# A change to a kernel

A Trainium2 kernel in Tile for eight cores. Each change is traced through the code before it is run; then its result is given, and at the end why.

## The inputs

From the reference program:

~~~python
kernel_name = 'mk_decoder_postln_d1_seqx_r4_93de76'
~~~

The reference program's inputs, by name, type and shape, before any split over the cores:

~~~text
x: bfloat16 [8, 256, 512]
ctx_2048: bfloat16 [8, 256, 512]
L0_attn_Wq: bfloat16 [512, 512]
L0_attn_Wk: bfloat16 [512, 512]
L0_attn_Wv: bfloat16 [512, 512]
L0_attn_Wo: bfloat16 [512, 512]
L0_attn_Wdown: bfloat16 [32, 32]
L0_attn_Wup: bfloat16 [32, 32]
L0_xattn_decay: bfloat16 [1, 16, 1]
L0_ffn_gate_cp: bfloat16 [8134]
L0_ffn_up_cp: bfloat16 [8134]
L0_ffn_down_cp: bfloat16 [8134]
~~~

## The kernel

This version passes the check below.

~~~python
import numpy as np
import ml_dtypes
import concourse.bass as bass
from concourse import mybir
BF = mybir.dt.bfloat16
F32 = mybir.dt.float32
AF = mybir.ActivationFunctionType
OP = mybir.AluOpType
AX = mybir.AxisListType
GROUPS = [list(range(8))]
NC_PTS = 8134
N_W = 1 << 20
STEP = (NC_PTS - 1) / (N_W - 1)
EPS = 1e-5
SC = 2.0 ** -30
RCLAMP = 1e24 * SC
VMAX = float(np.finfo(np.float32).max) / 512 * SC * SC
PAD = 16 + 3 * NC_PTS + 16
def input_shard_spec():
    return {
        "x": (("core_a", "core_b", "hbm"), None, None),
        "ctx_2048": (("core_a", "core_b", "hbm"), None, None),
        "L0_attn_Wq": (("core_a", "core_b"), "hbm"),
        "L0_attn_Wk": (("core_a", "core_b"), "hbm"),
        "L0_attn_Wv": (("core_a", "core_b"), "hbm"),
        "L0_attn_Wo": (("core_a", "core_b"), "hbm"),
    }
def _catmull(f):
    return np.stack([
        0.5 * (-f + 2 * f * f - f ** 3),
        0.5 * (2 - 5 * f * f + 3 * f ** 3),
        0.5 * (f + 4 * f * f - 3 * f ** 3),
        0.5 * (-f * f + f ** 3),
    ])
def _base(r):
    return 1016 * r + (5 * r) // 8 - 2
def _spline_tables():
    p = np.arange(128.0)
    s = (p - 63.5) / 64
    basis = np.stack([s ** 0, s, 2 * s ** 2 - 1, 4 * s ** 3 - 3 * s])
    pinv = np.linalg.pinv(basis.T)
    q = np.arange(8192)
    t0 = 128 * q * STEP
    i0 = np.minimum(np.floor(t0).astype(int), NC_PTS - 2)
    d = t0 - i0
    u = d[None, :] + STEP * p[:, None]
    c0 = np.einsum("kp,jpq->jkq", pinv, _catmull(u))
    c1 = np.einsum("kp,jpq->jkq", pinv, _catmull(u - 1))
    seg0 = np.zeros((5, 4, 8192))
    seg1 = np.zeros((5, 4, 8192))
    seg0[:4] = c0
    seg1[1:] = c1
    high = u >= 1
    first = (d + STEP * 64 < 1) | (i0 >= NC_PTS - 2)
    high[:, i0 >= NC_PTS - 2] = False
    a = np.where(first, seg0, seg1)
    b = np.where(first, seg1 - seg0, seg0 - seg1)
    mask = np.where(first[None], high, ~high)
    table = np.zeros((8, 2, 2, 4, 8, 512), np.float32)
    for r in range(8):
        for half in range(2):
            qq = 1024 * r + 512 * half + np.arange(512)
            t = np.arange(512)
            start = _base(r) + 127 * (4 * half + t // 128) + t % 128
            for o in range(5):
                c = i0[qq] - 1 + o
                live = (np.abs(a[o][:, qq]).sum(0) + np.abs(b[o][:, qq]).sum(0)) > 0
                c = np.clip(c, 0, NC_PTS - 1)
                j = c - start
                assert np.all((j[live] >= 0) & (j[live] < 8)), (r, half, o)
                for kind, co in ((0, a), (1, b)):
                    for k in range(4):
                        tt = t[live]
                        np.add.at(table[r, half, kind, k], (j[live], tt), co[o, k, qq][live])
    table = table.reshape(8, 128, 512)
    lhs = np.zeros((2, 2, 4, 8, 128), np.float32)
    lhs[:] = basis[None, None, :, None, :]
    lhs = lhs.reshape(128, 128).astype(ml_dtypes.bfloat16)
    mask = mask.astype(np.float32).reshape(128, 8, 1024).transpose(1, 0, 2)
    return table.astype(ml_dtypes.bfloat16), lhs, np.ascontiguousarray(mask).astype(np.uint8)
def kernel(tc, ins, outs):
    nc = tc.nc
    PE, DVE, ACT, POOL, SP = nc.tensor, nc.vector, nc.scalar, nc.gpsimd, nc.sync
    x_d = ins["x"]
    ctx_d = ins["ctx_2048"]
    out = outs[0]
    table, basis, mask = _spline_tables()
    bf = ml_dtypes.bfloat16
    tab_d = nc.inline_tensor(table, name="spl_table")
    mask_d = nc.inline_tensor(mask, name="spl_mask")
    cst = np.zeros((128, 580), np.float32)
    cst[:, :128] = np.eye(128)
    cst[:, 128:132] = np.kron(np.eye(4), np.ones((32, 1)))
    kind = np.arange(128)[:, None] // 32 % 2
    cst[:, 324:452] = basis.astype(np.float32) * (kind == 0)
    cst[:, 452:580] = basis.astype(np.float32) * (kind == 1)
    cst[:8, 132:196] = np.tile(np.eye(8), (1, 8))
    cst[:4, 196:324] = np.kron(np.eye(4), np.ones((1, 32)))
    cst_d = nc.inline_tensor(cst.astype(bf), name="consts")
    pad_d = nc.dram_tensor("cp_pad", [PAD], BF)
    scale = float(1.0 / np.sqrt(32.0))
    from contextlib import ExitStack
    with ExitStack() as top:
        sb = top.enter_context(tc.tile_pool(name="sb", bufs=1))
        psS = top.enter_context(tc.tile_pool(name="psS", bufs=3, space=bass.MemoryType.PSUM))
        psA = top.enter_context(tc.tile_pool(name="psA", bufs=2, space=bass.MemoryType.PSUM))
        def bank(shape, dt=F32):
            return psA.tile(shape, dt, name="a", tag="a")
        def two_banks(shape):
            return psS.tile(shape, F32, name="s", tag="s")
        def evac(eng, o, i):
            if eng is ACT:
                ACT.copy(out=o, in_=i)
            else:
                eng.tensor_copy(out=o, in_=i)
        allQK = sb.tile([128, 8, 2, 2, 128], BF, name="allQK")
        allVO = sb.tile([128, 8, 2, 2, 128], BF, name="allVO")
        allGU = [sb.tile([128, 8, 2, 4, 128], BF, name=f"allGU{h}") for h in range(2)]
        allD = sb.tile([128, 8, 1024], BF, name="allD")
        every = [sb.tile([128, 8, 512], BF, name=f"every{t}") for t in range(2)]
        cc = top.enter_context(tc.collective(
            replica_groups=GROUPS, sems=7,
            shared_outs=[allQK[:], allVO[:], allGU[0][:], allGU[1][:], allD[:], every[0][:], every[1][:]]))
        top.enter_context(tc.manual_schedule())
        wqk = sb.tile([128, 2, 256], BF, name="wqk")
        wvo = sb.tile([128, 2, 256], BF, name="wvo")
        c_sb = sb.tile([128, 580], BF, name="c_sb")
        wds = sb.tile([128, 32], BF, name="wds")
        wus = sb.tile([128, 32], BF, name="wus")
        x_sb = sb.tile([128, 2, 512], BF, name="x_sb")
        ctx_sb = sb.tile([128, 2, 512], BF, name="ctx_sb")
        spl_l = (c_sb[:, 324:452], c_sb[:, 452:580])
        dec = sb.tile([4, 4], BF, name="dec")
        cps = [ins[n] for n in ("L0_ffn_gate_cp", "L0_ffn_up_cp", "L0_ffn_down_cp")]
        ident = c_sb[:, 0:128]
        def stacked(w):
            return bass.AP(w.tensor, w.offset, [[0, 4], [32, 32], [1, 32]])
        wd_d, wu_d = ins["L0_attn_Wdown"], ins["L0_attn_Wup"]
        edges = bass.AP(pad_d[:].tensor, 0, [[PAD - 16, 2], [1, 16]])
        POOL.dma_start(out=edges, in_=bass.AP(cps[0][:].tensor, 0, [[0, 2], [1, 16]]))
        tab = sb.tile([128, 512], BF, name="tab")
        msk = sb.tile([128, 1024], mybir.dt.uint8, name="msk")
        cpw = sb.tile([8, 3, 1024], BF, name="cpw")
        def windows(eng, p, m):
            src0 = pad_d[bass.ds(p * 1016 + (p * 5) // 8 + (14 + m * NC_PTS), 1)]
            eng.dma_start(out=cpw[:, m, :].rearrange("j (b s) -> j b s", b=8),
                          in_=bass.AP(src0.tensor, src0.offset, [[1, 8], [127, 8], [1, 128]]))
        def pad_copy(eng, m):
            eng.dma_start(out=pad_d[16 + m * NC_PTS:16 + (m + 1) * NC_PTS], in_=cps[m][:])
        pad_copy(SP, 0)
        ACT.dma_start(out=wds[:], in_=stacked(wd_d[:, :]))
        SP.dma_start(out=wqk[:, 0], in_=ins["L0_attn_Wq"][:, :])
        pad_copy(ACT, 1)
        SP.dma_start(out=wqk[:, 1], in_=ins["L0_attn_Wk"][:, :])
        pad_copy(ACT, 2)
        ACT.dma_start(out=c_sb[:], in_=cst_d[:])
        ACT.dma_start(out=x_sb[:], in_=x_d[0].rearrange("(t p) d -> p t d", p=128))
        pid_sp = SP.partition_id()
        windows(SP, pid_sp, 0)
        windows(SP, pid_sp, 1)
        SP.dma_start(out=wvo[:, 0], in_=ins["L0_attn_Wv"][:, :])
        SP.dma_start(out=wvo[:, 1], in_=ins["L0_attn_Wo"][:, :])
        SP.dma_start(out=ctx_sb[:], in_=ctx_d[0].rearrange("(t p) d -> p t d", p=128))
        with nc.allow_non_contiguous_dma(reason="16 elements"):
            SP.dma_start(out=dec[:], in_=ins["L0_xattn_decay"].rearrange("a (c h) b -> h (a c b)", h=4))
        windows(SP, pid_sp, 2)
        pid = POOL.partition_id()
        POOL.dma_start(out=tab[:], in_=tab_d[bass.ds(pid, 1), :, :].rearrange("a p t -> (a p) t"))
        POOL.dma_start(out=msk[:], in_=mask_d[bass.ds(pid, 1), :, :].rearrange("a p t -> (a p) t"))
        mhalf = sb.tile([128, 1], F32, name="mhalf")
        junk = sb.tile([128, 2], F32, name="junk")
        DVE.memset(mhalf[:], -0.5)
        ACT.activation(out=junk[:, 0:1], in_=mhalf[:], func=AF.Exp)
        ones = sb.tile([128, 128], BF, name="ones")
        DVE.memset(ones[:], 1.0)
        zeros = sb.tile([128, 512], BF, name="zeros")
        DVE.memset(zeros[:], 0.0)
        bdq = sb.tile([128, 128], BF, name="bdq")
        bdu = sb.tile([128, 128], BF, name="bdu")
        DVE.memset(bdq[:], 0.0)
        DVE.memset(bdu[:], 0.0)
        def warm(n, psum, cols=512):
            for _ in range(n):
                PE.matmul(psum, lhsT=ones[:], rhs=zeros[:, 0:cols], start=True, stop=True)
        negm = sb.tile([128, 2, 4, 128], BF, name="negm")
        DVE.memset(negm[:], 0.0)
        v_aug = sb.tile([128, 2, 16, 33], BF, name="v_aug")
        DVE.memset(v_aug[:, :, :, 32:33], 1.0)
        def block_diag(o, src):
            for b in range(4):
                DVE.tensor_copy(out=o[32 * b:32 * b + 32, 32 * b:32 * b + 32], in_=src[32 * b:32 * b + 32, :])
        def fold(w, rhs, dst, eng):
            pw = bank([128, 2, 2, 128])
            for c in range(2):
                for i in range(2):
                    PE.matmul(pw[:, c, i], lhsT=w[:, i, 128 * c:128 * c + 128], rhs=rhs[i], start=True, stop=True)
            evac(eng, dst[:], pw[:])
        warm_tile = two_banks([128, 2, 512])
        warm(4, warm_tile[:, 0])
        block_diag(bdq, wds)
        mineQK = sb.tile([128, 2, 2, 128], BF, name="mineQK")
        fold(wqk, (bdq[:], bdq[:]), mineQK, DVE)
        cc.remote_dma_broadcast_einops(allQK[:], mineQK[:], remote_sem=cc.sems[0], repeat="R p c i o -> S p R c i o")
        cc.wait_inc(cc.sems[0], 16, acquire=[allQK[:]])
        POOL.dma_start(out=wus[:], in_=stacked(wu_d[:, :]))
        mineVO = sb.tile([128, 2, 2, 128], BF, name="mineVO")
        bdv = sb.tile([128, 128], BF, name="bdv")
        bdqT = sb.tile([128, 128], BF, name="bdqT")
        def up_1():
            pt = bank([128, 128], BF)
            PE.transpose(pt[:], bdq[:], ident)
            ACT.copy(out=bdqT[:], in_=pt[:])
        def up_2():
            block_diag(bdu, wus)
            pt = bank([128, 128])
            PE.matmul(pt[:], lhsT=bdqT[:], rhs=bdu[:], start=True, stop=True)
            ACT.copy(out=bdv[:], in_=pt[:])
        def send_vo():
            fold(wvo, (bdv[:], ident), mineVO, ACT)
            cc.remote_dma_broadcast_einops(allVO[:], mineVO[:], remote_sem=cc.sems[1], repeat="R p c i o -> S p R c i o")
            cc.wait_inc(cc.sems[1], 16, acquire=[allVO[:]])
        def across(W, c, i):
            return W[:].rearrange("p (oc h) c i o -> p oc h c i o", h=2)[:, :, c // 2, c % 2, i]
        mineGU = sb.tile([128, 2, 2, 4, 128], BF, name="mineGU")
        mineD = sb.tile([128, 16, 64], BF, name="mineD")
        rep = c_sb[0:8, 132:196]
        prods = {}
        def spline_in(m):
            prods[m] = sb.tile([128, 512], BF, name="prod", bufs=3)
            pr = bank([128, 512])
            for h in range(2):
                PE.matmul(pr[64 * h:64 * h + 64], lhsT=rep, rhs=cpw[:, m, 512 * h:512 * h + 512], start=True, stop=True,
                          tile_position=(0, 64 * h), skip_group_check=True)
            DVE.tensor_tensor(out=prods[m][:], in0=pr[:], in1=tab[:], op=OP.mult)
        ABs = {}
        def spline_1(m, half):
            AB = ABs[m, half] = two_banks([128, 2, 512])
            for kind in range(2):
                lo = 64 * half
                PE.matmul(AB[:, kind], lhsT=spl_l[kind][lo:lo + 64, :], rhs=prods[m][lo:lo + 64, :], start=True, stop=(kind == 1))
        def spline_2(m, half):
            AB = ABs[m, half]
            tmp = sb.tile([128, 512], BF, name="spl_tmp", bufs=3)
            DVE.tensor_tensor(out=tmp[:], in0=AB[:, 1], in1=msk[:, 512 * half:512 * half + 512], op=OP.mult)
            PE.matmul(AB[:, 0], lhsT=ident, rhs=tmp[:], start=False, stop=True)
            ACT.copy(out=mineGU[:, half, m], in_=AB[:, 0].rearrange("p (i c) -> p c i", c=4))
        def down_1(k):
            half, lo = k // 2, 256 * (k % 2)
            AB = ABs[2, k] = bank([128, 2, 256])
            for kind in (1, 0):
                row = 64 * half
                PE.matmul(AB[:, kind], lhsT=spl_l[kind][row:row + 64, :], rhs=prods[2][row:row + 64, lo:lo + 256],
                          start=True, stop=(kind == 1))
        def down_2(k):
            AB = ABs[2, k]
            tmp = sb.tile([128, 256], BF, name="spl_tmp", bufs=3)
            DVE.tensor_tensor(out=tmp[:], in0=AB[:, 1], in1=msk[:, 256 * k:256 * k + 256], op=OP.mult)
            PE.matmul(AB[:, 0], lhsT=ident, rhs=tmp[:], start=False, stop=True)
            ACT.copy(out=mineD[:, :, 16 * k:16 * k + 16], in_=AB[:, 0].rearrange("p (i c) -> p c i", c=16))
        def send_gu(half):
            cc.remote_dma_broadcast_einops(allGU[half][:], mineGU[:, half], remote_sem=cc.sems[2 + half],
                                           repeat="R p m c i -> S p R m c i")
            cc.wait_inc(cc.sems[2 + half], 16, acquire=[allGU[half][:]])
        def send_d():
            cc.remote_dma_broadcast_einops(allD[:].rearrange("p r (c h) -> p r c h", c=16), mineD[:], remote_sem=cc.sems[4],
                                           repeat="R p c h -> S p R c h")
            cc.wait_inc(cc.sems[4], 16, acquire=[allD[:]])
        def transposed(src):
            pt = bank([128, 4, 256], BF)
            for t in range(2):
                for c in range(4):
                    PE.transpose(pt[:, c, 128 * t:128 * t + 128], src[:, t, 128 * c:128 * c + 128], ident)
            return pt
        xT = sb.tile([128, 4, 256], BF, name="xT")
        kv = sb.tile([128, 4, 256], F32, name="kv")
        rT = sb.tile([128, 4, 256], BF, name="rT")
        rC = sb.tile([128, 4, 256], BF, name="rC")
        r1 = sb.tile([128, 2, 512], F32, name="r1")
        decf = sb.tile([128, 4], F32, name="decf")
        def scan_in():
            pt = transposed(ctx_sb)
            ACT.activation(out=kv[:], in_=pt[:], func=AF.Square, scale=float(np.sqrt(SC)))
            pdec = bank([128, 4])
            PE.matmul(pdec[:], lhsT=c_sb[0:4, 196:324], rhs=dec[:], start=True, stop=True)
            DVE.tensor_copy(out=decf[:], in_=pdec[:])
        def scan(c):
            DVE.tensor_tensor_scan(out=rT[:, c], data0=decf[:, c:c + 1].to_broadcast([128, 256]), data1=kv[:, c], initial=0.0,
                                   op0=OP.mult, op1=OP.add)
        def clamp():
            DVE.tensor_scalar(out=rC[:], in0=rT[:], scalar1=-RCLAMP, scalar2=RCLAMP, op0=OP.max, op1=OP.min)
        def scan_out(t):
            pr = bank([128, 512], BF)
            for c in range(4):
                PE.transpose(pr[:, 128 * c:128 * c + 128], rC[:, c, 128 * t:128 * t + 128], ident)
            ACT.activation(out=r1[:, t], in_=pr[:], func=AF.Copy, bias=SC)
        qk = sb.tile([128, 4, 2, 256], BF, name="qk")
        nmT = sb.tile([128, 2, 4, 128], BF, name="nmT")
        yN = sb.tile([128, 2, 512], BF, name="yN")
        yT = sb.tile([128, 4, 256], BF, name="yT")
        def proj(g, eng):
            pp = bank([128, 2, 256])
            for i in range(2):
                for c in range(4):
                    PE.matmul(pp[:, i], lhsT=allQK[:, 2 * g + c // 2, c % 2, i], rhs=xT[:, c, :],
                              start=(c == 0), stop=(c == 3))
            evac(eng, qk[:, g], pp[:])
        def vproj(t, eng):
            pv = bank([128, 512])
            for c in range(4):
                PE.matmul(pv[:].rearrange("p (r o) -> p r o", r=4), lhsT=xT[:, c, 128 * t:128 * t + 128],
                          rhs=across(allVO, c, 0), start=(c == 0), stop=(c == 3))
            evac(eng, v_aug[:, t, :, 0:32], pv[:].rearrange("p (h e) -> p h e", h=16))
        def scores_max(t, gp, hp):
            s = two_banks([128, 2, 2, 256])
            for j in range(2):
                for hl in range(2):
                    lo, g = 64 * hp + 32 * hl, 2 * gp + j
                    PE.matmul(s[:, hl, j], lhsT=qk[lo:lo + 32, g, 0, 128 * t:128 * t + 128], rhs=qk[lo:lo + 32, g, 1, :],
                              start=True, stop=True)
            nm = negm[:, t, 2 * gp:2 * gp + 2].rearrange("p j (h r) -> p h j r", h=4)[:, 2 * hp:2 * hp + 2, :, 0]
            DVE.tensor_reduce(out=nm, in_=s[:], axis=AX.X, op=OP.max, negate=True)
        def max_T(t, gp):
            pn = bank([128, 2, 128], BF)
            for j in range(2):
                PE.transpose(pn[:, j], negm[:, t, 2 * gp + j], ident)
            DVE.tensor_copy(out=nmT[:, t, 2 * gp:2 * gp + 2], in_=pn[:])
        Ps = {}
        ys = {}
        def probs(t, gp, hp):
            st = two_banks([128, 2, 2, 256])
            warm(2 if hp == 0 else 0, st[:, 0].rearrange("p j n -> p (j n)"))
            for j in range(2):
                for kt in range(2):
                    for hl in range(2):
                        lo, g = 64 * hp + 32 * hl, 2 * gp + j
                        PE.matmul(st[:, hl, j, 128 * kt:128 * kt + 128], lhsT=qk[lo:lo + 32, g, 1, 128 * kt:128 * kt + 128],
                                  rhs=qk[lo:lo + 32, g, 0, 128 * t:128 * t + 128], start=True, stop=False)
                    for hl in range(2):
                        lo, g = 64 * hp + 32 * hl, 2 * gp + j
                        PE.matmul(st[:, hl, j, 128 * kt:128 * kt + 128], lhsT=ones[lo:lo + 32, :], rhs=nmT[lo:lo + 32, t, g, :],
                                  start=False, stop=True)
            P = sb.tile([128, 2, 2, 256], BF, name="P", bufs=6)
            ACT.activation(out=P[:], in_=st[:], func=AF.Exp, scale=scale)
            Ps[t, gp, hp] = P
        def values(t, gp):
            y = ys[t, gp] = bank([128, 8, 33])
            warm(2, y[:].rearrange("p h e -> p (h e)"), 264)
            for hp in range(2):
                for j in range(2):
                    for hl in range(2):
                        hh = 4 * j + 2 * hp + hl
                        for kt in range(2):
                            PE.matmul(y[:, hh], lhsT=Ps[t, gp, hp][:, hl, j, 128 * kt:128 * kt + 128], rhs=v_aug[:, kt, 8 * gp + hh, :],
                                      start=(kt == 0), stop=(kt == 1))
        def normalise(t, gp):
            y = ys[t, gp]
            rc = sb.tile([128, 8, 1], F32, name="rc", bufs=2)
            DVE.reciprocal(out=rc[:], in_=y[:, :, 32:33])
            DVE.tensor_tensor(out=yN[:, t, 256 * gp:256 * gp + 256].rearrange("p (h e) -> p h e", h=8), in0=y[:, :, 0:32],
                              in1=rc[:].to_broadcast([128, 8, 32]), op=OP.mult)
        def values_T(t, gp):
            py = bank([128, 2, 128], BF)
            for j in range(2):
                PE.transpose(py[:, j], yN[:, t, 256 * gp + 128 * j:256 * gp + 128 * j + 128], ident)
            ACT.copy(out=yT[:, 2 * gp:2 * gp + 2, 128 * t:128 * t + 128], in_=py[:])
        x2 = sb.tile([128, 2, 512], BF, name="x2")
        x2T = sb.tile([128, 2, 4, 128], BF, name="x2T")
        def ln_stats(src, name):
            st6 = sb.tile([128, 6], F32, name=name + "s6", bufs=2)
            mv = sb.tile([128, 2], F32, name=name + "mv", bufs=2)
            DVE.bn_stats(out=st6[:], in_=src)
            DVE.bn_aggr(out=mv[:], in_=st6[:])
            return mv
        def rsqrt(src, name):
            rs = sb.tile([128, 1], F32, name=name, bufs=2)
            POOL.tensor_tensor(out=rs[:], in0=src, in1=mhalf[:], op=OP.pow)
            return rs
        pos = {}
        def out_proj(t):
            po = pos[t] = bank([128, 512])
            PE.matmul(po[:], lhsT=ident, rhs=x_sb[:, t], start=True, stop=False)
            for g in range(4):
                PE.matmul(po[:].rearrange("p (r o) -> p r o", r=4), lhsT=yT[:, g, 128 * t:128 * t + 128],
                          rhs=across(allVO, g, 1), start=False, stop=(g == 3))
        def norm1(t):
            po = pos[t]
            mv1 = ln_stats(po[:], "l1")
            gt = sb.tile([128, 512], BF, name="gt", bufs=2)
            DVE.scalar_tensor_tensor(out=gt[:], in0=po[:], scalar=mv1[:, 0:1], in1=r1[:, t], op0=OP.subtract, op1=OP.mult)
            e1 = sb.tile([128, 4], F32, name="e1", bufs=2)
            DVE.tensor_scalar(out=e1[:, 0:1], in0=mv1[:, 1:2], scalar1=EPS, scalar2=EPS * SC * SC, op0=OP.add, op1=OP.mult)
            DVE.tensor_scalar(out=e1[:, 1:2], in0=mv1[:, 1:2], scalar1=EPS, scalar2=VMAX, op0=OP.add, op1=OP.mult)
            mv2 = ln_stats(gt[:], "l2")
            return gt, e1, mv2
        def norm2(t, gt, e1, mv2):
            DVE.tensor_tensor(out=e1[:, 2:3], in0=mv2[:, 1:2], in1=e1[:, 0:1], op=OP.add)
            rs = rsqrt(e1[:, 2:3], "rs2")
            DVE.tensor_tensor(out=e1[:, 3:4], in0=mv2[:, 1:2], in1=e1[:, 1:2], op=OP.is_le)
            return gt, e1, mv2, rs
        def norm2_end(t, gt, e1, mv2, rs):
            rm = sb.tile([128, 1], F32, name="rm", bufs=2)
            DVE.tensor_tensor(out=rm[:], in0=rs[:], in1=e1[:, 3:4], op=OP.mult)
            DVE.tensor_scalar(out=x2[:, t], in0=gt[:], scalar1=mv2[:, 0:1], scalar2=rm[:], op0=OP.subtract, op1=OP.mult)
        def x2_T(t):
            pt = bank([128, 4, 128], BF)
            for c in range(4):
                PE.transpose(pt[:, c], x2[:, t, 128 * c:128 * c + 128], ident)
            ACT.copy(out=x2T[:, t], in_=pt[:])
        inter = [sb.tile([128, 16, 128], BF, name=f"inter{t}") for t in range(2)]
        fin = [sb.tile([128, 512], BF, name=f"fin{t}") for t in range(2)]
        def gate_up(t, q4):
            gu = two_banks([128, 2, 4, 128])
            for j in range(4):
                r, half = (4 * q4 + j) % 8, q4 // 2
                for m in range(2):
                    for c in range(4):
                        PE.matmul(gu[:, m, j], lhsT=allGU[half][:, r, m, c], rhs=x2T[:, t, c, :], start=(c == 0), stop=(c == 3))
            si = sb.tile([128, 4, 128], BF, name="si", bufs=3)
            ACT.activation(out=si[:], in_=gu[:, 0], func=AF.Silu)
            DVE.tensor_tensor(out=inter[t][:, 4 * q4:4 * q4 + 4], in0=gu[:, 1], in1=si[:], op=OP.mult)
        def down(pd, t, q4):
            for k in range(4 * q4, 4 * q4 + 4):
                ic = 2 * (k % 8) + k // 8
                rhs = allD[:].rearrange("p r (c h) -> p r c h", c=16)[:, :, ic, :]
                PE.matmul(pd[:].rearrange("p (r h) -> p r h", r=8), lhsT=inter[t][:, k], rhs=rhs, start=False, stop=(k == 15))
        def start_down(t):
            pd = bank([128, 512])
            PE.matmul(pd[:], lhsT=ident, rhs=x2[:, t], start=True, stop=False)
            return pd
        def finish(t, pd):
            mv = ln_stats(pd[:], "l3")
            e3 = sb.tile([128, 1], F32, name="e3", bufs=2)
            DVE.tensor_scalar(out=e3[:], in0=mv[:, 1:2], scalar1=EPS, scalar2=None, op0=OP.add)
            rs = rsqrt(e3[:], "rs3")
            DVE.tensor_scalar(out=fin[t][:], in0=pd[:], scalar1=mv[:, 0:1], scalar2=rs[:], op0=OP.subtract, op1=OP.mult)
            cc.remote_dma_broadcast_einops(every[t][:], fin[t][:], remote_sem=cc.sems[5 + t], repeat="R p f -> S p R f")
            cc.wait_inc(cc.sems[5 + t], 16, acquire=[every[t][:]])
            SP.dma_start(out=out[:, 128 * t:128 * t + 128, :].rearrange("b p d -> p b d"), in_=every[t][:])
        warm(2, warm_tile[:, 0])
        spline_in(0)
        spline_in(1)
        spline_1(0, 0)
        spline_1(1, 0)
        pt = transposed(x_sb)
        spline_2(0, 0)
        DVE.tensor_copy(out=xT[:, 0:2], in_=pt[:, 0:2])
        ACT.copy(out=xT[:, 2:4], in_=pt[:, 2:4])
        up_1()
        spline_1(0, 1)
        spline_2(1, 0)
        up_2()
        spline_1(1, 1)
        spline_2(0, 1)
        send_vo()
        send_gu(0)
        spline_2(1, 1)
        send_gu(1)
        proj(0, ACT)
        proj(1, ACT)
        scores_max(0, 0, 0)
        scores_max(0, 0, 1)
        proj(2, ACT)
        proj(3, ACT)
        scan_in()
        max_T(0, 0)
        probs(0, 0, 0)
        scores_max(0, 1, 0)
        probs(0, 0, 1)
        vproj(0, ACT)
        scan(0)
        scores_max(0, 1, 1)
        vproj(1, ACT)
        scan(1)
        values(0, 0)
        normalise(0, 0)
        max_T(0, 1)
        probs(0, 1, 0)
        scores_max(1, 0, 0)
        scan(2)
        probs(0, 1, 1)
        values_T(0, 0)
        scores_max(1, 0, 1)
        scan(3)
        clamp()
        values(0, 1)
        normalise(0, 1)
        max_T(1, 0)
        probs(1, 0, 0)
        scores_max(1, 1, 0)
        values_T(0, 1)
        scan_out(0)
        probs(1, 0, 1)
        out_proj(0)
        n0 = norm1(0)
        n0 = norm2(0, *n0)
        scores_max(1, 1, 1)
        norm2_end(0, *n0)
        values(1, 0)
        normalise(1, 0)
        x2_T(0)
        max_T(1, 1)
        probs(1, 1, 0)
        probs(1, 1, 1)
        values_T(1, 0)
        ACT.activation(out=junk[:, 1:2], in_=mhalf[:], func=AF.Silu)
        spline_in(2)
        gate_up(0, 0)
        values(1, 1)
        normalise(1, 1)
        down_1(0)
        down_2(0)
        down_1(1)
        gate_up(0, 1)
        down_2(1)
        values_T(1, 1)
        scan_out(1)
        out_proj(1)
        n1 = norm1(1)
        n1 = norm2(1, *n1)
        down_1(2)
        down_2(2)
        down_1(3)
        down_2(3)
        send_d()
        gate_up(0, 2)
        norm2_end(1, *n1)
        gate_up(0, 3)
        x2_T(1)
        gate_up(1, 0)
        pd = start_down(0)
        for q4 in range(4):
            down(pd, 0, q4)
        gate_up(1, 1)
        finish(0, pd)
        gate_up(1, 2)
        pd = start_down(1)
        down(pd, 1, 0)
        down(pd, 1, 1)
        gate_up(1, 3)
        down(pd, 1, 2)
        down(pd, 1, 3)
        finish(1, pd)
~~~

## The check

Each version is built for the chip and then run in the instruction-level simulator with its race detector on. The run must end, and the outputs must be finite and agree with the reference within bounds. A version can fail by a data race, a semaphore race, a deadlock, NaN or inf, wrong values, a read of memory that it has not written, or a refusal by the build. The simulator fills memory that was never written with NaN and refuses most reads of bytes that still belong to an earlier tile. Tile gives a tile its slot at its first write; tiles of one tag take their slots in the order in which the code first writes them, while other ready work may be reordered; a deadlock over slots is found when the kernel is built.

## Change 1, to the kernel above

~~~diff
--- before.py
+++ after.py
@@ -142,27 +142,27 @@
         msk = sb.tile([128, 1024], mybir.dt.uint8, name="msk")
         cpw = sb.tile([8, 3, 1024], BF, name="cpw")
         def windows(eng, p, m):
-            src0 = pad_d[bass.ds(p * 1016 + (p * 5) // 8 + (14 + m * NC_PTS), 1)]
+            src0 = pad_d[bass.ds(p * 1016 + (p * 5) // 8 + (14 + (m + 1) % 3 * NC_PTS), 1)]
             eng.dma_start(out=cpw[:, m, :].rearrange("j (b s) -> j b s", b=8),
                           in_=bass.AP(src0.tensor, src0.offset, [[1, 8], [127, 8], [1, 128]]))
         def pad_copy(eng, m):
-            eng.dma_start(out=pad_d[16 + m * NC_PTS:16 + (m + 1) * NC_PTS], in_=cps[m][:])
+            eng.dma_start(out=pad_d[16 + (m + 1) % 3 * NC_PTS:16 + ((m + 1) % 3 + 1) * NC_PTS], in_=cps[m][:])
         pad_copy(SP, 0)
         ACT.dma_start(out=wds[:], in_=stacked(wd_d[:, :]))
         SP.dma_start(out=wqk[:, 0], in_=ins["L0_attn_Wq"][:, :])
         pad_copy(ACT, 1)
         SP.dma_start(out=wqk[:, 1], in_=ins["L0_attn_Wk"][:, :])
-        pad_copy(ACT, 2)
         ACT.dma_start(out=c_sb[:], in_=cst_d[:])
+        SP.dma_start(out=ctx_sb[:], in_=ctx_d[0].rearrange("(t p) d -> p t d", p=128))
         ACT.dma_start(out=x_sb[:], in_=x_d[0].rearrange("(t p) d -> p t d", p=128))
         pid_sp = SP.partition_id()
         windows(SP, pid_sp, 0)
         windows(SP, pid_sp, 1)
-        SP.dma_start(out=wvo[:, 0], in_=ins["L0_attn_Wv"][:, :])
-        SP.dma_start(out=wvo[:, 1], in_=ins["L0_attn_Wo"][:, :])
-        SP.dma_start(out=ctx_sb[:], in_=ctx_d[0].rearrange("(t p) d -> p t d", p=128))
+        ACT.dma_start(out=wvo[:, 0], in_=ins["L0_attn_Wv"][:, :])
+        ACT.dma_start(out=wvo[:, 1], in_=ins["L0_attn_Wo"][:, :])
         with nc.allow_non_contiguous_dma(reason="16 elements"):
             SP.dma_start(out=dec[:], in_=ins["L0_xattn_decay"].rearrange("a (c h) b -> h (a c b)", h=4))
+        pad_copy(SP, 2)
         windows(SP, pid_sp, 2)
         pid = POOL.partition_id()
         POOL.dma_start(out=tab[:], in_=tab_d[bass.ds(pid, 1), :, :].rearrange("a p t -> (a p) t"))
@@ -196,7 +196,7 @@
                     PE.matmul(pw[:, c, i], lhsT=w[:, i, 128 * c:128 * c + 128], rhs=rhs[i], start=True, stop=True)
             evac(eng, dst[:], pw[:])
         warm_tile = two_banks([128, 2, 512])
-        warm(4, warm_tile[:, 0])
+        warm(5, warm_tile[:, 0])
         block_diag(bdq, wds)
         mineQK = sb.tile([128, 2, 2, 128], BF, name="mineQK")
         fold(wqk, (bdq[:], bdq[:]), mineQK, DVE)
@@ -244,19 +244,25 @@
             DVE.tensor_tensor(out=tmp[:], in0=AB[:, 1], in1=msk[:, 512 * half:512 * half + 512], op=OP.mult)
             PE.matmul(AB[:, 0], lhsT=ident, rhs=tmp[:], start=False, stop=True)
             ACT.copy(out=mineGU[:, half, m], in_=AB[:, 0].rearrange("p (i c) -> p c i", c=4))
-        def down_1(k):
+        def quarter_1(m, k):
             half, lo = k // 2, 256 * (k % 2)
-            AB = ABs[2, k] = bank([128, 2, 256])
+            AB = ABs[m, k] = bank([128, 2, 256])
             for kind in (1, 0):
                 row = 64 * half
-                PE.matmul(AB[:, kind], lhsT=spl_l[kind][row:row + 64, :], rhs=prods[2][row:row + 64, lo:lo + 256],
+                PE.matmul(AB[:, kind], lhsT=spl_l[kind][row:row + 64, :], rhs=prods[m][row:row + 64, lo:lo + 256],
                           start=True, stop=(kind == 1))
-        def down_2(k):
-            AB = ABs[2, k]
-            tmp = sb.tile([128, 256], BF, name="spl_tmp", bufs=3)
+        def quarter_2(m, k):
+            AB = ABs[m, k]
+            tmp = ABs[m, k, "tmp"] = sb.tile([128, 256], BF, name="spl_tmp", bufs=3)
             DVE.tensor_tensor(out=tmp[:], in0=AB[:, 1], in1=msk[:, 256 * k:256 * k + 256], op=OP.mult)
-            PE.matmul(AB[:, 0], lhsT=ident, rhs=tmp[:], start=False, stop=True)
-            ACT.copy(out=mineD[:, :, 16 * k:16 * k + 16], in_=AB[:, 0].rearrange("p (i c) -> p c i", c=16))
+        def quarter_3(m, k):
+            AB = ABs[m, k]
+            PE.matmul(AB[:, 0], lhsT=ident, rhs=ABs[m, k, "tmp"][:], start=False, stop=True)
+            if m < 2:
+                i = 64 * (k % 2)
+                ACT.copy(out=mineGU[:, k // 2, m, :, i:i + 64], in_=AB[:, 0].rearrange("p (i c) -> p c i", c=4))
+            else:
+                ACT.copy(out=mineD[:, :, 16 * k:16 * k + 16], in_=AB[:, 0].rearrange("p (i c) -> p c i", c=16))
         def send_gu(half):
             cc.remote_dma_broadcast_einops(allGU[half][:], mineGU[:, half], remote_sem=cc.sems[2 + half],
                                            repeat="R p m c i -> S p R m c i")
@@ -277,9 +283,7 @@
         rC = sb.tile([128, 4, 256], BF, name="rC")
         r1 = sb.tile([128, 2, 512], F32, name="r1")
         decf = sb.tile([128, 4], F32, name="decf")
-        def scan_in():
-            pt = transposed(ctx_sb)
-            ACT.activation(out=kv[:], in_=pt[:], func=AF.Square, scale=float(np.sqrt(SC)))
+        def decays():
             pdec = bank([128, 4])
             PE.matmul(pdec[:], lhsT=c_sb[0:4, 196:324], rhs=dec[:], start=True, stop=True)
             DVE.tensor_copy(out=decf[:], in_=pdec[:])
@@ -342,9 +346,12 @@
             P = sb.tile([128, 2, 2, 256], BF, name="P", bufs=6)
             ACT.activation(out=P[:], in_=st[:], func=AF.Exp, scale=scale)
             Ps[t, gp, hp] = P
+        def open_y(t, gp):
+            ys[t, gp] = bank([128, 8, 33])
+        def warm_y(t, gp, n):
+            warm(n, ys[t, gp][:].rearrange("p h e -> p (h e)"), 264)
         def values(t, gp):
-            y = ys[t, gp] = bank([128, 8, 33])
-            warm(2, y[:].rearrange("p h e -> p (h e)"), 264)
+            y = ys[t, gp]
             for hp in range(2):
                 for j in range(2):
                     for hl in range(2):
@@ -436,52 +443,56 @@
             cc.remote_dma_broadcast_einops(every[t][:], fin[t][:], remote_sem=cc.sems[5 + t], repeat="R p f -> S p R f")
             cc.wait_inc(cc.sems[5 + t], 16, acquire=[every[t][:]])
             SP.dma_start(out=out[:, 128 * t:128 * t + 128, :].rearrange("b p d -> p b d"), in_=every[t][:])
-        warm(2, warm_tile[:, 0])
+        warm(9, warm_tile[:, 0])
         spline_in(0)
         spline_in(1)
         spline_1(0, 0)
+        pt = transposed(ctx_sb)
+        ACT.activation(out=kv[:], in_=pt[:], func=AF.Square, scale=float(np.sqrt(SC)))
         spline_1(1, 0)
         pt = transposed(x_sb)
         spline_2(0, 0)
         DVE.tensor_copy(out=xT[:, 0:2], in_=pt[:, 0:2])
         ACT.copy(out=xT[:, 2:4], in_=pt[:, 2:4])
         up_1()
-        spline_1(0, 1)
         spline_2(1, 0)
+        decays()
         up_2()
-        spline_1(1, 1)
-        spline_2(0, 1)
         send_vo()
         send_gu(0)
-        spline_2(1, 1)
-        send_gu(1)
         proj(0, ACT)
         proj(1, ACT)
+        scan(0)
+        scan(1)
         scores_max(0, 0, 0)
         scores_max(0, 0, 1)
         proj(2, ACT)
         proj(3, ACT)
-        scan_in()
         max_T(0, 0)
         probs(0, 0, 0)
         scores_max(0, 1, 0)
         probs(0, 0, 1)
         vproj(0, ACT)
-        scan(0)
+        scan(2)
+        vproj(1, ACT)
         scores_max(0, 1, 1)
-        vproj(1, ACT)
-        scan(1)
+        open_y(0, 0)
+        warm_y(0, 0, 2)
         values(0, 0)
         normalise(0, 0)
         max_T(0, 1)
         probs(0, 1, 0)
         scores_max(1, 0, 0)
-        scan(2)
+        quarter_1(0, 2)
+        quarter_2(0, 2)
         probs(0, 1, 1)
+        quarter_3(0, 2)
         values_T(0, 0)
+        scan(3)
         scores_max(1, 0, 1)
-        scan(3)
         clamp()
+        open_y(0, 1)
+        warm_y(0, 1, 3)
         values(0, 1)
         normalise(0, 1)
         max_T(1, 0)
@@ -495,48 +506,61 @@
         n0 = norm2(0, *n0)
         scores_max(1, 1, 1)
         norm2_end(0, *n0)
+        open_y(1, 0)
+        warm_y(1, 0, 6)
         values(1, 0)
         normalise(1, 0)
         x2_T(0)
         max_T(1, 1)
         probs(1, 1, 0)
         probs(1, 1, 1)
+        ACT.activation(out=junk[:, 1:2], in_=mhalf[:], func=AF.Silu)
         values_T(1, 0)
-        ACT.activation(out=junk[:, 1:2], in_=mhalf[:], func=AF.Silu)
+        gate_up(0, 0)
+        quarter_1(0, 3)
+        open_y(1, 1)
+        values(1, 1)
+        quarter_2(0, 3)
+        normalise(1, 1)
         spline_in(2)
-        gate_up(0, 0)
-        values(1, 1)
-        normalise(1, 1)
-        down_1(0)
-        down_2(0)
-        down_1(1)
         gate_up(0, 1)
-        down_2(1)
+        quarter_3(0, 3)
         values_T(1, 1)
         scan_out(1)
         out_proj(1)
         n1 = norm1(1)
+        quarter_1(1, 2)
+        quarter_2(1, 2)
         n1 = norm2(1, *n1)
-        down_1(2)
-        down_2(2)
-        down_1(3)
-        down_2(3)
-        send_d()
-        gate_up(0, 2)
+        quarter_1(1, 3)
+        quarter_2(1, 3)
+        quarter_3(1, 2)
+        quarter_3(1, 3)
+        send_gu(1)
         norm2_end(1, *n1)
-        gate_up(0, 3)
         x2_T(1)
         gate_up(1, 0)
+        for k in range(2):
+            quarter_1(2, k)
+            quarter_2(2, k)
+        gate_up(1, 1)
+        for k in range(2):
+            quarter_3(2, k)
+        for k in range(2, 4):
+            quarter_1(2, k)
+            quarter_2(2, k)
+        gate_up(0, 2)
+        for k in range(2, 4):
+            quarter_3(2, k)
+        send_d()
+        gate_up(0, 3)
+        gate_up(1, 2)
         pd = start_down(0)
         for q4 in range(4):
             down(pd, 0, q4)
-        gate_up(1, 1)
+        gate_up(1, 3)
         finish(0, pd)
-        gate_up(1, 2)
         pd = start_down(1)
-        down(pd, 1, 0)
-        down(pd, 1, 1)
-        gate_up(1, 3)
-        down(pd, 1, 2)
-        down(pd, 1, 3)
+        for q4 in range(4):
+            down(pd, 1, q4)
         finish(1, pd)
~~~

### Trace

1. Hunks in diff order.
 - `windows` and `pad_copy`: segment `m` of DRAM `pad_d` moves to position `(m + 1) % 3`.
 - DMA queues: `pad_copy(…, 2)` goes from ACT to SP, after `windows` 0 and 1. `ctx_sb` loads earlier on SP. Both `wvo` halves move to ACT.
 - Warm counts: 4 to 5, later 2 to 9, on `warm_tile` (tag `s`).
 - `down_1`/`down_2` become `quarter_1`/`2`/`3`, for any `m`: one tag `a` bank each, `spl_tmp`, writing `mineGU` or `mineD`.
 - `scan_in` becomes inline transposes plus `decays`.
 - `values` is split into `open_y`, `warm_y` and `values`.
 - The main order: half 1 of gate/up is computed by quarters later, `send_gu(1)` and `send_d` move, and scans, `gate_up` and `down` are reordered.

2. Layout of `pad_d`. With NC_PTS = 8134, PAD = 32 + 24402 = 24434. Position 0 is elements 16 to 8149, position 1 is 8150 to 16283, position 2 is 16284 to 24417. `edges` writes 0 to 15 and 24418 to 24433. After the change gate (m=0) is at position 1, up (m=1) at 2, down (m=2) at 0. Copy and window use the same shift, so each window is centred on its own segment.

3. Question: how far does a window reach outside its segment? The start is `p * 1016 + (p * 5) // 8 + 14 + pos * NC_PTS`, and the pattern `[[1, 8], [127, 8], [1, 128]]` covers offsets 0 to 7 + 889 + 127 = 1023.
 - p=0: starts at 14 + pos·8134, two elements before the segment.
 - p=3: 3048 + 1 + 14 = 3063 to 4086 within a position, inside.
 - p=7: 7112 + 4 + 14 = 7130 to 8153, and the segment ends at 8149, so four elements run past it.
 So core 0 needs two neighbour elements on the left and core 7 needs four on the right.

4. Who writes those neighbours, and when?
 - `windows(SP, pid_sp, 0)`, position 1. Core 0 starts at 14 + 8134 = 8148, so it reads 8148 and 8149. They are the last two elements of position 0. The only writer is `pad_copy(SP, 2)`, covering 16 to 8149. `edges` does not cover them.
 - Core 7's right overrun is the head of position 2, written by `pad_copy(ACT, 1)`, which the code issues before.
 - `windows(SP, pid_sp, 1)`, position 2: left neighbour in position 1 from `pad_copy(SP, 0)`, right neighbour 24418 to 24421 from `edges`. Covered.
 - `windows(SP, pid_sp, 2)`, position 0: left 14 and 15 from `edges`, right from position 1. Covered.
 In program order on SP the sequence is `windows` 0, `windows` 1, `dec`, then `pad_copy(SP, 2)`. Elements 8148 and 8149 are therefore unwritten when core 0's gate window reads them. Tracked dependencies can only make the later copy wait for the earlier read; they cannot put the write first.
 In the version before, gate sat at position 0 and its left neighbours were the edge elements; all three copies preceded the windows.

5. Does the unwritten pair get used? On core 0, `cpw[0, 0, 0]` = pad[8148], `cpw[0, 0, 1]` = pad[8149] and `cpw[1, 0, 0]` = pad[8149]. `spline_in(0)` replicates with `PE.matmul(..., lhsT=rep, rhs=cpw[:, m, ...])`. `rep` is a 0/1 matrix, and its K = 8 sum multiplies every j row of a column, so a NaN in rows 0 or 1 of columns 0 and 1 spreads over all 64 output rows of those columns.
 Question: could `tab` mask it? `start` is -2 for t=0 and `c` is clipped to at least 0, so live j is at least 2 and j 0 and 1 have zero weight. But `DVE.tensor_tensor(out=prods[m][:], in0=pr[:], in1=tab[:], op=OP.mult)` gives NaN · 0 = NaN, and zero weights protect only against finite neighbours. The unwritten DRAM is filled with NaN, so `prods[0]` columns 0 and 1 hold NaN.

6. Onward path. `spline_1(0, 0)` contracts over rows 0 to 63, so `AB[:, 0]` columns 0 and 1 are NaN. `spline_2(0, 0)` copies them to `mineGU[:, 0, 0, c, 0]`. `send_gu(0)` broadcasts to all cores, and `gate_up(0, 0)` feeds Silu and `inter`. `finish` writes NaN into the outputs of every core.

7. Quarters: are indices right? k=2: half 1, `lo` 0, mask 512 to 767, `mineGU[:, 1, m, :, 0:64]`. k=3: `lo` 256, mask 768 to 1023, i 64 to 127. The source `(i c)` with c=4 and 256 columns gives i=64. For m=2 the `mineD` slice is the old one. Halves 0 and 1 of gate/up are all written before their sends.

8. Accumulation in `quarter_1`: [128, 2, 256] fp32 is 2 KiB, one bank. kind 1 goes first with start, kind 0 second with start. The Trainium skill's PSUM page says `first_mm` clears bits but not data, over the whole bank; kind 1's data survives for `quarter_2`, and kind 0's bits stay set, so `quarter_3` with `start=False` adds. Closed.

9. Slots of tag `a` (2). The tight place: `quarter_1(0, 3)` holds one, `values(1, 1)` the other, then `spline_in(2)` needs a third before `quarter_3(0, 3)`. `normalise(1, 1)` frees y beforehand, and slots come from a free pool, so that slot serves. Elsewhere at most two are live: `quarter_1(1, 2)` and `(1, 3)` come after `norm1(1)`, the last reader of `po`; the pairs 2,0/2,1 and 2,2/2,3 close before more open. `spl_tmp` has at most two live of 3; `prod` has three of 3.

10. Order of consumers. `kv` and `decf` are written before `scan(0)`; `clamp` follows `scan(3)`. `gate_up(0, 2)` follows `send_gu(1)`; `down` follows `send_d` and all four `gate_up(0, …)`. `pd` for t=1 opens after `gate_up(1, 3)`. `warm_y` writes zeros with start on a bank that `values` then restarts. Each wait/increment pair keeps its own semaphore. These close.

11. Weighing. One fault is certain on every schedule: core 0's gate window takes elements 8148 and 8149 before `pad_copy(SP, 2)` writes them. Its nature is an uninitialised read, and with NaN-filled memory it is met as NaN at the spline product or in the output, since the zero table weights do not cancel it. A slot deadlock at step 9 is the lesser risk. Forecast: failure by NaN, with a reported unwritten read as the near alternative.

Verdict before the run: it produces NaN or inf (chance of passing: 7 in 100).

### Result

The version produced NaN or inf.

~~~text
concourse.bass_interp.WorkerFailure: Worker process crashed during simulation: 1 (exit code 1)
Worker 1 raised bass_rust.NonfiniteError: cp_pad has 3 nan elements, 0.03662109375%
~~~

## Trying a fix

Step 4 found it: core 0's gate window reads 8148 and 8149 before `pad_copy(SP, 2)` writes them. The message's 3 NaN are 0.03662109375% of 8 · 8 · 128 = 8192 elements read: 8148 once and 8149 twice. The copy must precede `windows(SP, pid_sp, 0)`.

~~~diff
--- before.py
+++ after.py
@@ -156,4 +156,5 @@
         SP.dma_start(out=ctx_sb[:], in_=ctx_d[0].rearrange("(t p) d -> p t d", p=128))
         ACT.dma_start(out=x_sb[:], in_=x_d[0].rearrange("(t p) d -> p t d", p=128))
+        pad_copy(SP, 2)
         pid_sp = SP.partition_id()
         windows(SP, pid_sp, 0)
@@ -163,5 +164,4 @@
         with nc.allow_non_contiguous_dma(reason="16 elements"):
             SP.dma_start(out=dec[:], in_=ins["L0_xattn_decay"].rearrange("a (c h) b -> h (a c b)", h=4))
-        pad_copy(SP, 2)
         windows(SP, pid_sp, 2)
         pid = POOL.partition_id()
~~~

With the copy traced before the first window, all three segments and the edges are written before any window reads, and Tile adds the waits. The rotated layout, the other queue moves and the quarters stay. The patch adds no tile and no DMA, so slot counts do not change. The failing run had already passed the build. What remains is a race or wrong value later in the new order, which steps 7 to 10 make unlikely. Chance of passing: 90 in 100.

The patched version passed the check.

The run confirms that the moved `pad_copy(SP, 2)` cures the fault; the patched version was not run on a chip. The rotated layout, the SP queue for the copy and the quarters stay. Given up is the late copy: gate and up windows are again issued after it. "The copy must precede" is too strong: a gap with written elements before the gate segment, with positions shifted to match, would also supply what core 0 reads.

## Why change 1 failed

The rule that decides the case comes from the stated check: memory never written is NaN, and a DMA that reads it is refused even where its later weight is zero. Before the change gate stood at position 0 beside the elements that `edges` writes, and all three copies preceded the windows.

The two elements fill three entries of `cpw`, and these meet zero entries of `tab`, since `c` is clipped to 0, so any finite leftover contributes nothing; a NaN or inf bit pattern left in that DRAM would not cancel (not run).

On a chip, with finite leftover bytes, the result is unchanged and only the checker objects.

The trace in hindsight. Step 4 decided it: elements 8148 and 8149 have one writer, and it is issued after the read. The three `cpw` entries that step 5 lists are the same reads that the message counts.

Step 11 is false in "met as NaN at the spline product or in the output": the message reports it in `cp_pad`, at the window read, before any matmul takes the data. Step 6's route to the outputs was therefore not reached (not run).

Step 11's lesser risk, the slot deadlock of step 9, is settled by the patched version: the patch leaves those lines alone and it passed. The window arithmetic of steps 2 and 3 recounts correctly.

To carry over. When segments packed side by side in DRAM are permuted or their copies moved after some reads, compute the first and last element of each core's window and name the writer of every overrun element, with its place before that read.
